# A change to a kernel

A Trainium2 kernel in Tile for eight cores. Each change is traced through the code before it is run; then its result is given, and at the end why.

## The inputs

From the reference program:

~~~python
kernel_name = 'mk_xattn_ffn_d1_seqx_r4_634a4f'
~~~

The reference program's inputs, by name, type and shape, before any split over the cores:

~~~text
x: bfloat16 [8, 256, 512]
ctx_2048: bfloat16 [8, 256, 512]
L0_xattn_time_decay: bfloat16 [512]
L0_xattn_time_first: bfloat16 [512]
L0_ffn_gate_weight: bfloat16 [64, 512]
L0_ffn_Wg: bfloat16 [64, 352, 512]
L0_ffn_Wu: bfloat16 [64, 352, 512]
L0_ffn_Wd: bfloat16 [64, 512, 352]
L0_ffn_Sg: bfloat16 [704, 512]
L0_ffn_Su: bfloat16 [704, 512]
L0_ffn_Sd: bfloat16 [512, 704]
~~~

## The kernel

This version passes the check below.

~~~python
import numpy as np
from concourse import mybir
import concourse.bass as bass
from concourse.kernels.custom_comms.mesh import tile_mesh_einops_device
from concourse.libnrt import PhysicalAddress
from concourse.replica_groups import get_dma_mask_from_physical, logical_to_physical_core_id
bf = mybir.dt.bfloat16
f32 = mybir.dt.float32
i32 = mybir.dt.int32
u32 = mybir.dt.uint32
A = mybir.AluOpType
AF = mybir.ActivationFunctionType
AX = mybir.AxisListType
E8 = ("core_a", "core_b", "hbm")
RG = [list(range(8))]
NEG = -1e38
NT = 2048
DUM = 192
def input_shard_spec():
    return {
        "x": (E8, None, None),
        "ctx_2048": (E8, None, None),
        "L0_ffn_Wg": (E8, None, None),
        "L0_ffn_Wu": (E8, None, None),
        "L0_ffn_Wd": (E8, None, None),
    }
def _const_table():
    r = np.arange(128)
    R, e, h = r // 16, (r // 2) % 8, r % 2
    j = 2 * R + h
    mprev = ((e[:, None] == e[None, :]) & (j[:, None] < j[None, :])).astype(np.float32)
    esel = (e[:, None] == np.arange(8)[None, :]).astype(np.float32)
    cols = np.stack([e * 4096.0, np.where(j == 15, (e + 1) * 4096.0, 0.0), j * 1.0], 1)
    q = np.arange(16)
    p = (q[None, :] % 2) * 96 + r[:, None]
    m191 = (p == 191).astype(np.float32)
    sdum = np.where(m191 > 0, NT + DUM - 1, 0)
    return np.concatenate([mprev, esel, cols, p, m191, sdum, 1 - m191], 1).astype(np.float32)
def kernel(tc, ins, outs):
    nc = tc.nc
    x, ctx = ins["x"], ins["ctx_2048"]
    Wg, Wu, Wd = ins["L0_ffn_Wg"], ins["L0_ffn_Wu"], ins["L0_ffn_Wd"]
    Sg, Su, Sd = ins["L0_ffn_Sg"], ins["L0_ffn_Su"], ins["L0_ffn_Sd"]
    gate, td, tf = ins["L0_ffn_gate_weight"], ins["L0_xattn_time_decay"], ins["L0_xattn_time_first"]
    out = outs[0]
    V, S, G, PE = nc.vector, nc.scalar, nc.gpsimd, nc.tensor
    with (
        tc.tile_pool(name="c", bufs=1) as cp,
        tc.tile_pool(name="w", bufs=1) as wp,
        tc.tile_pool(name="dram", bufs=1, space=bass.MemoryType.DRAM) as dp,
        tc.tile_pool(name="ps", bufs=1, space=bass.MemoryType.PSUM) as pp,
        tc.tile_pool(name="r", bufs=2) as rp,
    ):
        kpc = tc.tile_pool(name="k", bufs=1)
        kp = kpc.__enter__()
        def ps(tag, bufs, shape, dt=f32):
            return pp.tile(shape, dt, tag=tag, bufs=bufs, name=f"ps{tag}")
        def after(later, earlier):
            tc.add_manual_dep(later if isinstance(later, mybir.Instruction) else later.ins, earlier.ins.name,
                              mybir.DependencyInfo(mybir.DependencyClass.NoSync, mybir.DependencyReason.DATA), reason="queue order")
        def exchange(out_ap, in_ap, stream, behind=None, trail=None, sizes=None, **pattern):
            with tc.collective(replica_groups=RG, shared_outs=[out_ap], sems=1, stream=stream) as cc:
                if behind is not None:
                    after(cc.barrier_signals[0], behind)
                inc = cc.remote_dma_broadcast_einops(out_ap, in_ap, remote_sem=cc.sems[0], sizes=sizes, **pattern)
                if trail is not None:
                    after(cc.triggers[-1], trail)
                cc.wait_inc(cc.sems[0], inc, acquire=[out_ap])
            return cc.triggers[-1]
        class Queue:
            gate = last = None
            def group(self):
                self.gate = self.last
            def _put(self, i):
                if self.gate is not None:
                    after(i, self.gate)
                self.last = i
                return i
            def matmul(self, *a, **k):
                return self._put(nc.tensor.matmul(*a, **k))
            def transpose(self, *a, **k):
                return self._put(nc.tensor.transpose(*a, **k))
        PQ = Queue()
        PA = lambda shape, dt=f32: ps("A", 3, shape, dt)
        PT = lambda shape, dt=f32: ps("T", 1, shape, dt)
        PL = lambda shape, dt=f32: ps("L", 2, shape, dt)
        PO = lambda shape, dt=f32: ps("O", 2, shape, dt)
        S.preload_act_table_set("natural_log_exp_and_others")
        xT = cp.tile([128, 4, 256], bf, name="xT")
        vT = cp.tile([128, 4, 256], bf, name="vT")
        gTb = cp.tile([128, 4, 64], bf, name="gTb")
        nc.sync.dma_start_transpose(out=xT[:], in_=x[0, :, :])
        nc.sync.dma_start_transpose(out=vT[:], in_=ctx[0, :, :])
        nc.sync.dma_start_transpose(out=gTb[:], in_=gate[:, :])
        wu8 = cp.tile([8, 128], bf, name="wu8")
        S.dma_start(out=wu8[0:4, :], in_=td.rearrange("(k p) -> k p", p=128))
        S.dma_start(out=wu8[4:8, :], in_=tf.rearrange("(k p) -> k p", p=128))
        tab = nc.inline_tensor(_const_table(), name="xconst")
        NCOL = 128 + 8 + 3 + 64
        ct = cp.tile([128, NCOL], f32, name="ct")
        S.dma_start(out=ct[:], in_=tab[:, :])
        esel, ecol = ct[:, 128:136], ct[:, 136:139]
        pcon, m191, sdum, n191 = (ct[0:96, 139 + 16 * i:155 + 16 * i] for i in range(4))
        ones = cp.tile([128, 128], bf, name="ones")
        V.memset(ones[:], 1.0)
        onem = cp.tile([128, 128], bf, name="onem")
        V.memset(onem[:], 1.0 / 512)
        ident = cp.tile([128, 128], bf, name="ident")
        G.affine_select(out=ident[:], in_=ones[:], compare_op=A.is_equal, fill=0.0, base=0, pattern=[[-1, 128]], channel_multiplier=1)
        triu = cp.tile([128, 128], bf, name="triu")
        G.affine_select(out=triu[:], in_=ones[:], compare_op=A.is_ge, fill=0.0, base=0, pattern=[[1, 128]], channel_multiplier=-1)
        rho = cp.tile([128, 8, 192], f32, name="rho")
        G.iota(rho[:], pattern=[[4096, 8], [1, 192]], base=0, channel_multiplier=0, allow_small_or_imprecise_dtypes=True)
        mprev = cp.tile([128, 128], bf, name="mprev")
        V.tensor_copy(out=mprev[:], in_=ct[:, 0:128])
        eselb = cp.tile([128, 8], bf, name="eselb")
        V.tensor_copy(out=eselb[:], in_=esel)
        epsT = cp.tile([128, 1], f32, name="epsT")
        V.memset(epsT[:], 1e-5)
        yp = dp.tile([NT + DUM, 512], bf, name="yp")
        old = dp.tile([8, 512], bf, name="old")
        hd = dp.tile([NT + DUM, 512], bf, name="hd")
        sgT = wp.tile([128, 4, 704], bf, name="sgT")
        suT = wp.tile([128, 4, 704], bf, name="suT")
        sdT = wp.tile([128, 6, 512], bf, name="sdT")
        nc.sync.dma_start_transpose(out=sgT[:], in_=Sg[:, :])
        nc.sync.dma_start_transpose(out=suT[:], in_=Su[:, :])
        nc.sync.dma_start_transpose(out=sdT[:, 0:5, :], in_=Sd[:, 0:640])
        nc.sync.dma_start_transpose(out=sdT[:, 5:6, :], in_=Sd[:, 576:704])
        wgT = [wp.tile([128, 4, 2, 352], bf, name=f"wg{e}") for e in range(4)]
        wuT = [wp.tile([128, 4, 2, 352], bf, name=f"wu{e}") for e in range(4)]
        wdT = [wp.tile([128, 3, 2, 512], bf, name=f"wd{e}") for e in range(4)]
        load_chain = []
        def load_pair(i, behind=None):
            es = slice(2 * i, 2 * i + 2)
            wd = Wd[es].rearrange("e c m -> (e c) m")
            for dst, src in ((wgT[i][:].rearrange("p k e m -> p k (e m)"), Wg[es].rearrange("e m c -> (e m) c")),
                             (wuT[i][:].rearrange("p k e m -> p k (e m)"), Wu[es].rearrange("e m c -> (e m) c")),
                             (wdT[i][:, 0:2].rearrange("p k e c -> p k (e c)"), wd[:, 0:256]),
                             (wdT[i][:, 2:3].rearrange("p k e c -> p k (e c)"), wd[:, 224:352])):
                load = nc.sync.dma_start_transpose(out=dst, in_=src)
                if load_chain:
                    after(load, load_chain[-1])
                load_chain.append(load)
                if behind is not None and not (i == 2 and len(load_chain) == 9):
                    tc.add_manual_dep(load.ins, behind.ins.name, mybir.DependencyInfo(mybir.DependencyClass.Sync, mybir.DependencyReason.DATA),
                                      reason="the first gathers go ahead of the remaining weights")
        load_pair(0)
        load_pair(1)
        zt = cp.tile([128, 1024], bf, name="zt")
        V.memset(zt[:], 0.0)
        nc.sync.dma_start(out=yp[0:NT, :].rearrange("(i p k) c -> p i (k c)", p=128, k=2), in_=zt[:].unsqueeze(1).to_broadcast([128, 8, 1024]))
        nc.sync.dma_start(out=yp[NT:NT + DUM, :].rearrange("(p k) c -> p (k c)", p=96), in_=zt[0:96, :])
        nc.sync.dma_start(out=hd[NT:NT + DUM, :].rearrange("(p k) c -> p (k c)", p=96), in_=zt[0:96, :])
        wups = PL([128, 8], bf)
        PE.transpose(wups[:], wu8[:], ident[0:8, 0:8])
        wu = cp.tile([128, 8], f32, name="wu")
        S.activation(out=wu[:, 4:8], in_=wups[:, 4:8], func=AF.Copy)
        nw = cp.tile([128, 4], f32, name="nw")
        S.activation(out=nw[:], in_=wups[:, 0:4], func=AF.Exp)
        S.activation(out=wu[:, 0:4], in_=nw[:], func=AF.Copy, scale=-1.0)
        nu = cp.tile([128, 4], f32, name="nu")
        S.activation(out=nu[:], in_=wups[:, 4:8], func=AF.Copy, scale=-1.0)
        kk = kp.tile([128, 4, 256], f32, name="kk")
        xc = kp.tile([128, 4, 256], f32, name="xc")
        sq = kp.tile([128, 4, 256], bf, name="sq")
        rs = kp.tile([128, 256], f32, name="rs")
        mp = PA([128, 256])
        for k in range(4):
            PE.matmul(mp[:], lhsT=onem[:], rhs=xT[:, k, :], start=(k == 0), stop=(k == 3))
        vp = PA([128, 256])
        for k in range(4):
            V.tensor_tensor(out=xc[:, k, :], in0=xT[:, k, :], in1=mp[:], op=A.subtract)
            S.activation(out=sq[:, k, :], in_=xc[:, k, :], func=AF.Square)
            PE.matmul(vp[:], lhsT=onem[:], rhs=sq[:, k, :], start=(k == 0), stop=(k == 3))
        S.activation(out=rs[:], in_=vp[:], func=AF.Ln, bias=epsT[:])
        S.activation(out=rs[:], in_=rs[:], func=AF.Exp, scale=-0.5)
        for k in range(4):
            V.tensor_tensor(out=kk[:, k, :], in0=xc[:, k, :], in1=rs[:], op=A.mult)
        gmp = PL([128, 64])
        for k in range(4):
            PE.matmul(gmp[:], lhsT=onem[:], rhs=gTb[:, k, :], start=(k == 0), stop=(k == 3))
        gc = kp.tile([128, 4, 64], f32, name="gc")
        V.tensor_tensor(out=gc[:], in0=gTb[:], in1=gmp[:].unsqueeze(1).to_broadcast([128, 4, 64]), op=A.subtract)
        ghi = cp.tile([128, 4, 64], bf, name="ghi")
        G.tensor_copy(out=ghi[:], in_=gc[:])
        glo = cp.tile([128, 4, 64], bf, name="glo")
        G.tensor_tensor(out=glo[:], in0=gc[:], in1=ghi[:], op=A.subtract)
        Pp = kp.tile([128, 4, 257], f32, name="Pp")
        Ap = kp.tile([128, 4, 257], f32, name="Ap")
        Bp = kp.tile([128, 4, 257], f32, name="Bp")
        G.memset(Pp[:, :, 0:1], NEG)
        G.memset(Ap[:, :, 0:1], 0.0)
        G.memset(Bp[:, :, 0:1], 0.0)
        x1 = kp.tile([128, 4, 256], f32, name="x1")
        x1b = cp.tile([128, 4, 256], bf, name="x1b")
        x1l = kp.tile([128, 4, 256], bf, name="x1l")
        lgp = PA([128, 2, 64])
        mp2 = PA([128, 256])
        for c in range(4):
            V.tensor_tensor_scan(out=Pp[:, c, 1:257], data0=wu[:, c:c + 1].to_broadcast([128, 256]), data1=kk[:, c, :], initial=NEG, op0=A.add, op1=A.max)
        for c in range(4):
            nw_c, u_c, nu_c = nw[:, c:c + 1], wu[:, 4 + c:5 + c], nu[:, c:c + 1]
            T = lambda nm: rp.tile([128, 256], f32, name=nm, bufs=3)
            s_, dec, d2, e1, e2, ev, n2, den = (T(n) for n in ("s_", "dec", "d2", "e1", "e2", "ev", "n2", "den"))
            G.tensor_tensor(out=s_[:], in0=kk[:, c, :], in1=Pp[:, c, 0:256], op=A.subtract)
            S.activation(out=dec[:], in_=s_[:], func=AF.Relu, bias=nw_c)
            S.activation(out=dec[:], in_=dec[:], func=AF.Exp, scale=-1.0)
            V.tensor_scalar(out=d2[:], in0=s_[:], scalar1=nw_c, scalar2=0.0, op0=A.add, op1=A.min)
            S.activation(out=d2[:], in_=d2[:], func=AF.Exp)
            S.activation(out=e1[:], in_=s_[:], func=AF.Relu, bias=u_c)
            S.activation(out=e1[:], in_=e1[:], func=AF.Exp, scale=-1.0)
            S.activation(out=e2[:], in_=s_[:], func=AF.Relu, bias=nu_c, scale=-1.0)
            S.activation(out=e2[:], in_=e2[:], func=AF.Exp, scale=-1.0)
            V.tensor_tensor_scan(out=Bp[:, c, 1:257], data0=dec[:], data1=d2[:], initial=0.0, op0=A.mult, op1=A.add)
            V.tensor_tensor(out=ev[:], in0=d2[:], in1=vT[:, c, :], op=A.mult)
            V.tensor_tensor_scan(out=Ap[:, c, 1:257], data0=dec[:], data1=ev[:], initial=0.0, op0=A.mult, op1=A.add)
            G.tensor_tensor(out=den[:], in0=e1[:], in1=Bp[:, c, 0:256], op=A.mult)
            G.tensor_tensor(out=den[:], in0=den[:], in1=e2[:], op=A.add)
            S.activation(out=den[:], in_=den[:], func=AF.Ln)
            S.activation(out=den[:], in_=den[:], func=AF.Exp, scale=-1.0)
            wkv_pool = G.tensor_tensor(out=n2[:], in0=e2[:], in1=vT[:, c, :], op=A.mult)
            V.tensor_tensor(out=e1[:], in0=e1[:], in1=Ap[:, c, 0:256], op=A.mult)
            V.tensor_tensor(out=n2[:], in0=n2[:], in1=e1[:], op=A.add)
            V.tensor_tensor(out=n2[:], in0=n2[:], in1=den[:], op=A.mult)
            V.tensor_tensor(out=x1[:, c, :], in0=n2[:], in1=xT[:, c, :], op=A.add)
            S.activation(out=x1b[:, c, :], in_=x1[:, c, :], func=AF.Copy)
            (V if c == 3 else G).tensor_tensor(out=x1l[:, c, :], in0=x1[:, c, :], in1=x1b[:, c, :], op=A.subtract)
            PE.matmul(mp2[:], lhsT=onem[:], rhs=x1b[:, c, :], start=(c == 0), stop=(c == 3))
            for a, b in ((x1b, ghi), (x1b, glo), (x1l, ghi)):
                for t in range(2):
                    PE.matmul(lgp[:, t, :], lhsT=a[:, c, t * 128:(t + 1) * 128], rhs=b[:, c, :], start=(c == 0 and b is ghi and a is x1b and t == 0), stop=(c == 3 and a is x1l and t == 1))
        xc2, sq2 = xc, sq
        vp2 = PA([128, 256])
        vtp = PL([128, 2])
        for k in range(4):
            V.tensor_tensor(out=xc2[:, k, :], in0=x1[:, k, :], in1=mp2[:], op=A.subtract)
            S.activation(out=sq2[:, k, :], in_=xc2[:, k, :], func=AF.Square)
            PE.matmul(vp2[:], lhsT=onem[:], rhs=sq2[:, k, :], start=(k == 0), stop=(k == 3))
        for t in range(2):
            for k in range(4):
                PE.matmul(vtp[:, t:t + 1], lhsT=sq2[:, k, t * 128:(t + 1) * 128], rhs=onem[:, 0:1], start=(k == 0), stop=(k == 3))
        rst = kp.tile([128, 2], f32, name="rst")
        S.activation(out=rst[:], in_=vtp[:], func=AF.Ln, bias=epsT[:])
        S.activation(out=rst[:], in_=rst[:], func=AF.Exp, scale=-0.5)
        rs2 = kp.tile([128, 256], f32, name="rs2")
        S.activation(out=rs2[:], in_=vp2[:], func=AF.Ln, bias=epsT[:])
        S.activation(out=rs2[:], in_=rs2[:], func=AF.Exp, scale=-0.5)
        gm = kp.tile([128, 2, 8], f32, name="gm")
        V.tensor_reduce(out=gm[:].rearrange("p t g -> p (t g)"), in_=lgp[:].rearrange("p t (g e) -> p (t g) e", e=8), axis=AX.X, op=A.max)
        g8 = kp.tile([128, 2, 8], f32, name="g8")
        for t in range(2):
            V.max(out=g8[:, t, :], in_=gm[:, t, :])
        pen = kp.tile([128, 2, 8], f32, name="pen")
        V.tensor_tensor(out=pen[:], in0=gm[:], in1=g8[:, :, 2:3].to_broadcast([128, 2, 8]), op=A.is_ge)
        V.tensor_scalar(out=pen[:], in0=pen[:], scalar1=-1.0, scalar2=1e30, op0=A.add, op1=A.mult)
        ml = kp.tile([128, 2, 64], f32, name="ml")
        V.tensor_tensor(out=ml[:].rearrange("p t (g e) -> p (t g) e", e=8), in0=lgp[:].rearrange("p t (g e) -> p (t g) e", e=8),
                        in1=pen[:].rearrange("p t g -> p (t g)").unsqueeze(2).to_broadcast([128, 16, 8]), op=A.add)
        m8 = kp.tile([128, 2, 8], f32, name="m8")
        for t in range(2):
            V.max(out=m8[:, t, :], in_=ml[:, t, :])
        sel = kp.tile([128, 2, 64], bf, name="sel")
        V.tensor_tensor(out=sel[:], in0=ml[:], in1=m8[:, :, 5:6].to_broadcast([128, 2, 64]), op=A.is_ge)
        nb = kp.tile([128, 2], f32, name="nb")
        nb_op = V.scalar_tensor_tensor(out=nb[:], in0=g8[:, :, 0], scalar=-1.0, in1=rst[:], op0=A.mult, op1=A.mult)
        ex = kp.tile([128, 2, 64], f32, name="ex")
        den_s = kp.tile([128, 2], f32, name="den_s")
        for t in range(2):
            S.activation(out=ex[:, t, :], in_=lgp[:, t, :], func=AF.Exp, scale=rst[:, t:t + 1], bias=nb[:, t:t + 1], accum_out=den_s[:, t:t + 1])
        V.reciprocal(out=den_s[:], in_=den_s[:])
        wsel = kp.tile([128, 2, 64], bf, name="wsel")
        for t in range(2):
            ws_op = V.scalar_tensor_tensor(out=wsel[:, t, :], in0=ex[:, t, :], scalar=den_s[:, t:t + 1], in1=sel[:, t, :], op0=A.mult, op1=A.mult)
        lwp = PO([64, 2, 256])
        for t in range(2):
            PQ.matmul(lwp[:, t, 0:128], lhsT=sel[:, t, :], rhs=triu[:], start=True, stop=True)
            PQ.matmul(lwp[:, t, 128:256], lhsT=wsel[:, t, :], rhs=ident[:], start=True, stop=True)
        LW = cp.tile([64, 2, 256], bf, name="LW")
        lw_dve = V.tensor_copy(out=LW[:, 0, :], in_=lwp[:, 0, :])
        lw_act = S.activation(out=LW[:, 1, :], in_=lwp[:, 1, :], func=AF.Copy)
        X = cp.tile([128, 260], bf, name="X")
        w_sent = exchange(X[:, 0:256], LW[:], "w", behind=wkv_pool, rearrange="R (S e) h f -> S (R e h) f")
        hb = cp.tile([128, 4, 256], bf, name="hb")
        for k in range(4):
            h_op = (G if k == 1 else V).tensor_tensor(out=hb[:, k, :], in0=xc2[:, k, :], in1=rs2[:], op=A.mult)
            if k != 1:
                after(h_op, nb_op)
        htok = cp.tile([128, 2, 512], bf, name="htok")
        for t in range(2):
            tp = (PT if t else PO)([128, 512], bf)
            for k in range(4):
                PQ.transpose(tp[:, k * 128:(k + 1) * 128], hb[:, k, t * 128:(t + 1) * 128], ident[:])
            if t == 0:
                late_act = S.activation(out=htok[:, t, :], in_=tp[:], func=AF.Copy)
                after(late_act, lw_act)
            else:
                after(V.tensor_copy(out=htok[:, t, :], in_=tp[:]), lw_dve)
        exchange(hd[0:NT, :].rearrange("(R k p) f -> R k p f", R=8, k=2), htok[:], "h", behind=wkv_pool, trail=w_sent, repeat="R p k f -> S R k p f")
        kpc.__exit__(None, None, None)
        lpc = tc.tile_pool(name="late", bufs=1, reuse_waits="tile")
        lt = lpc.__enter__()
        sact = cp.tile([128, 6, 256], bf, name="sact")
        base = cp.tile([128, 2, 512], f32, name="base")
        def shared_in(c):
            PQ.group()
            m0 = c * 128 if c < 5 else 576
            gu = PA([128, 2, 256])
            for i, wt in enumerate((sgT, suT)):
                for k in range(4):
                    PQ.matmul(gu[:, i, :], lhsT=wt[:, k, m0:m0 + 128], rhs=hb[:, k, :], start=(k == 0), stop=(k == 3))
            sg = rp.tile([128, 256], bf, name="sg")
            after(S.activation(out=sg[:], in_=gu[:, 0, :], func=AF.Silu), late_act)
            su = rp.tile([128, 256], bf, name="su")
            S.activation(out=su[:], in_=gu[:, 1, :], func=AF.Copy)
            G.tensor_tensor(out=sact[:, c, :], in0=su[:], in1=sg[:], op=A.mult)
        outs_ps = {}
        def shared_out(t, cs=range(6)):
            PQ.group()
            if 0 in cs:
                outs_ps[t] = PO([128, 512])
            o = outs_ps[t]
            tok = slice(t * 128, (t + 1) * 128)
            for c in cs:
                lo = 64 if c == 5 else 0
                PQ.matmul(o[:], lhsT=sact[lo:128, c, tok], rhs=sdT[lo:128, c, :], start=(c == 0), stop=False)
            if 5 in cs:
                for k in range(4):
                    PQ.matmul(o[:, k * 128:(k + 1) * 128], lhsT=x1b[:, k, tok], rhs=ident[:], start=False, stop=(k == 3))
                S.activation(out=base[:, t, :], in_=o[:], func=AF.Copy)
        shared_in(0)
        shared_in(1)
        cnt = cp.tile([128, 1], f32, name="cnt")
        V.tensor_copy(out=cnt[:], in_=X[:, 127:128])
        cps = PT([128, 16])
        PQ.group()
        PQ.matmul(cps[:, 0:1], lhsT=mprev[:], rhs=X[:, 127:128], start=True, stop=True)
        PQ.matmul(cps[:, 8:16], lhsT=X[:, 127:128].to_broadcast([128, 128]), rhs=eselb[:], start=True, stop=True)
        ab = cp.tile([128, 2], f32, name="ab")
        V.tensor_tensor(out=ab[:, 0:1], in0=cps[:, 0:1], in1=ecol[:, 0:1], op=A.add)
        V.tensor_scalar(out=ab[:, 1:2], in0=ab[:, 0:1], scalar1=cnt[:], scalar2=ecol[:, 1:2], op0=A.add, op1=A.max)
        nem = cp.tile([128, 8], f32, name="nem")
        V.tensor_scalar(out=nem[:], in0=cps[:, 8:16], scalar1=-1.0, scalar2=191.0, op0=A.add, op1=A.max)
        V.scalar_tensor_tensor(out=rho[:, :, 191], in0=nem[:], scalar=-191.0, in1=rho[:, :, 191], op0=A.add, op1=A.add)
        V.tensor_scalar(out=X[:, 256:257], in0=cps[:, 0:1], scalar1=-1.0, scalar2=None, op0=A.mult)
        V.scalar_tensor_tensor(out=X[:, 257:258], in0=cps[:, 0:1], scalar=-1.0, in1=X[:, 256:257], op0=A.mult, op1=A.subtract)
        V.tensor_copy(out=X[:, 258:259], in_=ecol[:, 2:3])
        pst = cp.tile([96, 16], f32, name="pst")
        V.tensor_tensor(out=pst[:].rearrange("p (e h) -> p e h", h=2), in0=m191.rearrange("p (e h) -> p e h", h=2),
                        in1=nem[0:96, :].unsqueeze(2).to_broadcast([96, 8, 2]), op=A.mult)
        V.tensor_tensor(out=pst[:], in0=pst[:], in1=pcon, op=A.max)
        thr = cp.tile([128, 1], f32, name="thr")
        V.tensor_scalar(out=thr[:], in0=cps[:, 0:1], scalar1=-1.0, scalar2=192.0, op0=A.mult, op1=A.add)
        oh = cp.tile([128, 8, 192], bf, name="oh")
        tokf = cp.tile([96, 16], f32, name="tokf")
        wsl = cp.tile([96, 16], f32, name="wsl")
        pl = cp.tile([96, 16], f32, name="pl")
        idg = cp.tile([96, 16], i32, name="idg")
        ids = cp.tile([96, 16], i32, name="ids")
        tmp = cp.tile([96, 16], f32, name="tmp")
        chain = []
        def lists(e0, e1):
            es, gs, n = slice(e0, e1), slice(2 * e0, 2 * e1), e1 - e0
            qs = range(2 * e0, 2 * e1)
            ga = rp.tile([128, 2, 192], bf, name="ga")
            first = V.tensor_scalar(out=ga[:, 0:n, :], in0=rho[:, es, :], scalar1=ab[:, 0:1], scalar2=None, op0=A.is_ge)
            if chain:
                after(first, chain[-1])
            chain.append(first)
            V.scalar_tensor_tensor(out=oh[:, es, :], in0=rho[:, es, :], scalar=ab[:, 1:2], in1=ga[:, 0:n, :], op0=A.is_lt, op1=A.mult)
            yield
            lhs = lambda q: oh[:, q // 2, (q % 2) * 96:(q % 2) * 96 + 96]
            sp = PL([96, 4, 4])
            PQ.group()
            for i, q in enumerate(qs):
                PQ.matmul(sp[:, i, 0:3], lhsT=lhs(q), rhs=X[:, 256:259], start=True, stop=True)
            found = V.scalar_tensor_tensor(out=pl[:, gs], in0=sp[:, 0:2 * n, 0], scalar=1.0, in1=pst[:, gs], op0=A.add, op1=A.add)
            after(found, chain[-1])
            V.tensor_tensor(out=pl[:, gs], in0=pl[:, gs], in1=sp[:, 0:2 * n, 1], op=A.add)
            V.tensor_scalar(out=tokf[:, gs], in0=sp[:, 0:2 * n, 2], scalar1=128.0, scalar2=None, op0=A.mult)
            lps = []
            for q0 in range(2 * e0, 2 * e1, 2):
                if q0 > 2 * e0:
                    yield
                    PQ.group()
                lp = PL([96, 2, 256])
                lw = rp.tile([96, 2, 128], f32, name="lw")
                for i in range(2):
                    PQ.matmul(lp[:, i, :], lhsT=lhs(q0 + i), rhs=X[:, 0:256], start=True, stop=True)
                for i in range(2):
                    qc = slice(q0 + i, q0 + i + 1)
                    j1 = rp.tile([96, 128], bf, name="j1")
                    V.tensor_scalar(out=j1[:], in0=lp[:, i, 0:128], scalar1=pl[:, qc], scalar2=0.0, op0=A.is_lt, op1=A.add, accum_out=tmp[:, qc])
                S.activation(out=lw[:], in_=lp[:, :, 128:256], func=AF.Copy)
                lps.append((q0, lp, lw))
            V.tensor_tensor(out=tokf[:, gs], in0=tokf[:, gs], in1=tmp[:, gs], op=A.add)
            V.scalar_tensor_tensor(out=tmp[:, gs], in0=tokf[:, gs], scalar=float(NT), in1=pcon[:, gs], op0=A.is_ge, op1=A.mult)
            V.tensor_tensor(out=tokf[:, gs], in0=tokf[:, gs], in1=tmp[:, gs], op=A.add)
            chain.append(V.tensor_copy(out=idg[:, gs], in_=tokf[:, gs]))
            for q0, lp, lw in lps:
                for i in range(2):
                    qc = slice(q0 + i, q0 + i + 1)
                    j2 = rp.tile([96, 128], bf, name="j2")
                    V.scalar_tensor_tensor(out=j2[:], in0=lp[:, i, 0:128], scalar=pl[:, qc], in1=lw[:, i, :], op0=A.is_equal, op1=A.mult, accum_out=wsl[:, qc])
            V.tensor_tensor(out=wsl[:, gs], in0=wsl[:, gs], in1=m191[:, gs], op=A.max)
            V.tensor_tensor(out=tmp[:, gs], in0=tokf[:, gs], in1=n191[:, gs], op=A.mult)
            V.tensor_tensor(out=ids[:, gs], in0=tmp[:, gs], in1=sdum[:, gs], op=A.add)
            yield
        shared_in(2)
        l01 = lists(0, 2)
        next(l01), next(l01)
        shared_in(3)
        next(l01)
        shared_in(4)
        shared_in(5)
        l23 = lists(2, 4)
        next(l23)
        shared_out(0)
        next(l23)
        shared_out(1, range(0, 2))
        next(l23)
        shared_out(1, range(2, 6))
        gts, bts = {}, {}
        def gather(e):
            gts[e] = []
            for q in (2 * e, 2 * e + 1):
                gt = rp.tile([96, 512], bf, name="gt", bufs=8)
                got = G.indirect_dma_start(out=gt[:], out_offset=None, in_=hd[:, :],
                                           in_offset=bass.IndirectOffsetOnAxis(ap=idg[:, q:q + 1].bitcast(u32), axis=0))
                gts[e].append(gt)
            return got
        def turn(e, behind=None):
            PQ.group()
            bt_ps = PT([128, 4, 192], bf)
            for hh, gt in enumerate(gts.pop(e)):
                for k in range(4):
                    PQ.transpose(bt_ps[:, k, hh * 96:(hh + 1) * 96], gt[:, k * 128:(k + 1) * 128], ident[0:96, 0:96])
            bts[e] = rp.tile([128, 4, 192], bf, name="bt")
            copy = V.tensor_copy(out=bts[e][:], in_=bt_ps[:])
            if behind is not None:
                after(copy, behind)
            chain.append(copy)
        prev = []
        every = [lt.tile([128, 7, 256], bf, name=f"every{i}") for i in range(4)]
        mark = cp.tile([1, 1], f32, name="mark")
        for e in range(4):
            got = gather(e)
            if e == 1:
                marked = G.memset(mark[:], 0.0)
                after(marked, got)
            elif e == 2:
                after(got, marked)
        for i in (2, 3):
            load_pair(i, marked)
        turn(0)
        for e in range(8):
            if e in (0, 2):
                ls = lists(e + 4, e + 6)
                next(ls)
            wg, wu_, wd = (w[e // 2][:, :, e % 2, :] for w in (wgT, wuT, wdT))
            bt = bts.pop(e)
            act = rp.tile([128, 3, 192], bf, name="act")
            sgl = rp.tile([128, 3, 192], bf, name="sgl")
            PQ.group()
            g01, u01, gu2 = PA([128, 2, 192]), PA([128, 2, 192]), PA([128, 2, 192])
            for dst, wt in ((g01, wg), (u01, wu_)):
                for c in range(2):
                    for k in range(4):
                        PQ.matmul(dst[:, c, :], lhsT=wt[:, k, c * 128:(c + 1) * 128], rhs=bt[:, k, :], start=(k == 0), stop=(k == 3))
            for i, wt in enumerate((wg, wu_)):
                for k in range(4):
                    PQ.matmul(gu2[:, i, :], lhsT=wt[:, k, 224:352], rhs=bt[:, k, :], start=(k == 0), stop=(k == 3))
            S.activation(out=sgl[:, 0:2, :], in_=g01[:], func=AF.Silu)
            V.tensor_tensor(out=act[:, 0:2, :], in0=u01[:], in1=sgl[:, 0:2, :], op=A.mult)
            S.activation(out=sgl[:, 2, :], in_=gu2[:, 0, :], func=AF.Silu)
            gated = V.tensor_tensor(out=act[:, 2, :], in0=gu2[:, 1, :], in1=sgl[:, 2, :], op=A.mult)
            if e < 7:
                turn(e + 1, gated)
            if e in (0, 2):
                next(ls)
            PQ.group()
            if 0 < e < 5:
                gather(e + 3)
            cur = []
            for hh in range(2):
                q = 2 * e + hh
                o = PO([96, 512])
                hs = slice(hh * 96, (hh + 1) * 96)
                PQ.matmul(o[:], lhsT=act[:, 0, hs], rhs=wd[:, 0, :], start=True, stop=False)
                PQ.matmul(o[:], lhsT=act[0:96, 1, hs], rhs=wd[0:96, 1, :], start=False, stop=False)
                PQ.matmul(o[:], lhsT=act[:, 2, hs], rhs=wd[:, 2, :], start=False, stop=True)
                ot = rp.tile([96, 512], bf, name="ot", bufs=6)
                if e < 7 or hh == 0:
                    S.activation(out=ot[:], in_=o[:], func=AF.Copy, scale=wsl[:, q:q + 1])
                else:
                    V.tensor_scalar(out=ot[:], in0=o[:], scalar1=wsl[:, q:q + 1], scalar2=None, op0=A.mult)
                if hh == 1:
                    nc.sync.dma_start(out=old[e:e + 1, :], in_=ot[95:96, :])
                sc = G.indirect_dma_start(out=yp[:, :], out_offset=bass.IndirectOffsetOnAxis(ap=ids[:, q:q + 1].bitcast(u32), axis=0),
                                          in_=ot[:], in_offset=None, compute_op=A.add)
                if hh == 1:
                    tc.declare_no_dep(sc.ins, first.ins, reason="the two halves of one expert's slots hold distinct rows")
                first = sc
                for p in prev:
                    tc.add_manual_dep(sc.ins, p.ins.name, mybir.DependencyInfo(mybir.DependencyClass.Sync, mybir.DependencyReason.DATA),
                                      reason="the experts' rows add up one expert after the other")
                cur.append(sc)
            prev = cur
            if e == 5:
                late = sc
            if e in (0, 2):
                next(ls)
            if 2 <= e < 6:
                after(V.memset(every[e - 2][:, 0:4, :], 0.0), gated)
                after(V.memset(every[e - 2][:, 4:7, :], 0.0), gated)
        th = cp.tile([64, 2], f32, name="th")
        exchange(th[:], thr[:], "w", behind=late, sizes={"h": 2, "e": 8}, rearrange="G (S e h) f -> S (G e) (h f)")
        ovf = cp.tile([64, 2, 128], bf, name="ovf")
        for t in range(2):
            V.scalar_tensor_tensor(out=ovf[:, t, :], in0=LW[:, t, 0:128], scalar=th[:, t:t + 1], in1=LW[:, t, 128:256], op0=A.is_ge, op1=A.mult)
        ypv = yp[0:NT, :].rearrange("(S k p) (h c) -> k h S p c", S=8, k=2, h=2)
        ov = out.rearrange("r (k p) (h c) -> k h p r c", p=128, h=2)
        ol = cp.tile([64, 512], bf, name="ol")
        ys = [lt.tile([128, 8, 256], bf, name=f"ys{i}") for i in range(4)]
        warm_ps = PA([128, 512])
        def warm(n):
            PQ.group()
            for _ in range(n):
                PQ.matmul(warm_ps[:], lhsT=ident[:], rhs=zt[:, 0:512], start=True, stop=True)
            PQ.group()
        warm(26)
        fin = [cp.tile([128, 256], bf, name=f"fin{i}") for i in range(4)]
        with tc.collective(replica_groups=RG, shared_outs=[ol[:]] + [t[:] for t in ys + every], sems=9, stream="y") as cc:
            after(cc.barrier_signals[0], late)
            part, done, home = cc.sems[0:4], cc.sems[4], cc.sems[5:9]
            def send(i):
                return cc.remote_dma_broadcast_einops(ys[i][:], ypv[i // 2, i % 2], remote_sem=part[i], local_sem=done, rearrange="R S p c -> S p R c")
            inc_ol = cc.remote_dma_broadcast_einops(ol[:], old[:, :], remote_sem=part[0], local_sem=done, repeat="R e c -> S (R e) c")
            incs = [send(i) for i in range(4)]
            for i in range(4):
                if i == 0:
                    cc.wait_inc(part[0], inc_ol + incs[0], acquire=[ol[:], ys[0][:]])
                else:
                    cc.wait_inc(part[i], incs[i], acquire=[ys[i][:]])
                t, h = i // 2, i % 2
                cs = slice(h * 256, (h + 1) * 256)
                o = PO([128, 256])
                for r in range(8):
                    PQ.matmul(o[:], lhsT=ident[:], rhs=ys[i][:, r, :], start=(r == 0), stop=False)
                PQ.matmul(o[:], lhsT=ovf[:, t, :], rhs=ol[:, cs], start=False, stop=True)
                V.tensor_tensor(out=fin[i][:], in0=o[:], in1=base[:, t, cs], op=A.add)
                for arm in tc.SwitchCoreId([mybir.EngineType.Pool]):
                    me = arm.logical % 8
                    phys = lambda r: logical_to_physical_core_id(arm.logical - me + r, arm.node_id_4)
                    root = phys(0)
                    pa = PhysicalAddress.from_phys(root, node_id=arm.node_id_4)
                    if me:
                        cc.remote_dma(every[i][:, me - 1, :], fin[i][:], remote_sem=home[i], pid=pa.pnc, routing_id=pa.rid,
                                      dma_engine_mask=get_dma_mask_from_physical(arm.pa.phys, root))
                    else:
                        n = sum(bin(get_dma_mask_from_physical(phys(r), root)).count("1") for r in range(1, 8))
                        cc.wait_inc(home[i], n, acquire=[every[i][:]])
            cc.wait_inc(done, 5 * nc.gpsimd.remote_dma_broadcast_local_sem_inc, acquire_for_writing=[old[:, :], yp[0:NT, :]], block_collective=True)
        with tc.If(nc.sync.partition_id() == 0):
            own = lambda i: nc.sync.dma_start(out=ov[i // 2, i % 2][:, 0, :], in_=fin[i][:])
            for i in range(3):
                own(i)
            for i in range(4):
                nc.sync.dma_start(out=ov[i // 2, i % 2][:, 1:8, :], in_=every[i][:])
                if i == 0:
                    own(3)
        lpc.__exit__(None, None, None)
~~~

## The check

Each version is built for the chip and then run in the instruction-level simulator with its race detector on. The run must end, and the outputs must be finite and agree with the reference within bounds. A version can fail by a data race, a semaphore race, a deadlock, NaN or inf, wrong values, a read of memory that it has not written, or a refusal by the build. The simulator fills memory that was never written with NaN and refuses most reads of bytes that still belong to an earlier tile. Tile gives a tile its slot at its first write; tiles of one tag take their slots in the order in which the code first writes them, while other ready work may be reordered; a deadlock over slots is found when the kernel is built. The race detector takes semaphore waits and drains, with what follows from them, as order. Queue order serves between TensorE's matmuls and transposes, except in the row-tile case below; on another engine it does not order a compute instruction's write after an earlier compute instruction's read, whatever the distance. It also counts as data races, when nothing orders them, two engines on one PSUM bank and 32-partition quadrant, reads included; two matmuls from different row tiles of one tiling mode into one bank and quadrant; and two Pool instructions in which different Q7 cores both read or both write the same 16 partitions, the cores being counted from each operand's start partition. A wait on an engine's compute instruction covers its earlier compute instructions. Most reads of SBUF or PSUM bytes last written under another tensor's name are refused, padding included.

## Change 1, to the kernel above

~~~diff
--- before.py
+++ after.py
@@ -16,6 +16,13 @@
 NEG = -1e38
 NT = 2048
 DUM = 192
+WKV_ORDER = (
+        "kk1G kk2V kk0G P2V s2V P0V kk3G f2r2A s0G P3V dm2V P1V dr2A f22A f1r0V dm0V f1r2A d22A de2A s3G s1V B2V f2r0A n2a2G "
+        "d20A dr0A dm3V f20A de0A dm1V ev2G f12A As2V dr1A d23A ev0G As0V de1A d21A f10A B0V f1r1A n2a0G den2G dn22V ev1V ev3G "
+        "ln2A f11A ex2A dr3A f2r1A t10V t12G n2b2G de3A den0V f21A B1V dn20G f1r3A ln0A n2c2G As1V den1V x12V f13A n2b0G ex0A "
+        "f2r3A n2a1G B3V dn21V As3V den3V t11G f23A n2c0G ln1A n2b1V x10V t13V ex1A n2c1V x1b2A dn23G n2a3G x1l2V x11G x1b0A "
+        "x1b1G mm2P x1l1G n2b3V x1l0V mm0P ln3A ex3A n2c3V x13V mm1P x1b3V x1l3V mm3P "
+)
 def input_shard_spec():
     return {
         "x": (E8, None, None),
@@ -112,9 +119,9 @@
         rho = cp.tile([128, 8, 192], f32, name="rho")
         G.iota(rho[:], pattern=[[4096, 8], [1, 192]], base=0, channel_multiplier=0, allow_small_or_imprecise_dtypes=True)
         mprev = cp.tile([128, 128], bf, name="mprev")
-        V.tensor_copy(out=mprev[:], in_=ct[:, 0:128])
+        G.tensor_copy(out=mprev[:], in_=ct[:, 0:128])
         eselb = cp.tile([128, 8], bf, name="eselb")
-        V.tensor_copy(out=eselb[:], in_=esel)
+        G.tensor_copy(out=eselb[:], in_=esel)
         epsT = cp.tile([128, 1], f32, name="epsT")
         V.memset(epsT[:], 1e-5)
         yp = dp.tile([NT + DUM, 512], bf, name="yp")
@@ -152,40 +159,47 @@
         nc.sync.dma_start(out=yp[0:NT, :].rearrange("(i p k) c -> p i (k c)", p=128, k=2), in_=zt[:].unsqueeze(1).to_broadcast([128, 8, 1024]))
         nc.sync.dma_start(out=yp[NT:NT + DUM, :].rearrange("(p k) c -> p (k c)", p=96), in_=zt[0:96, :])
         nc.sync.dma_start(out=hd[NT:NT + DUM, :].rearrange("(p k) c -> p (k c)", p=96), in_=zt[0:96, :])
-        wups = PL([128, 8], bf)
-        PE.transpose(wups[:], wu8[:], ident[0:8, 0:8])
-        wu = cp.tile([128, 8], f32, name="wu")
-        S.activation(out=wu[:, 4:8], in_=wups[:, 4:8], func=AF.Copy)
-        nw = cp.tile([128, 4], f32, name="nw")
-        S.activation(out=nw[:], in_=wups[:, 0:4], func=AF.Exp)
-        S.activation(out=wu[:, 0:4], in_=nw[:], func=AF.Copy, scale=-1.0)
-        nu = cp.tile([128, 4], f32, name="nu")
-        S.activation(out=nu[:], in_=wups[:, 4:8], func=AF.Copy, scale=-1.0)
+        class Line:
+            def __init__(self):
+                self.last = None
+            def __call__(self, i):
+                if self.last is not None:
+                    after(i, self.last)
+                self.last = i
+                return i
+        vq, sq_, gq, pq = Line(), Line(), Line(), Line()
         kk = kp.tile([128, 4, 256], f32, name="kk")
         xc = kp.tile([128, 4, 256], f32, name="xc")
         sq = kp.tile([128, 4, 256], bf, name="sq")
         rs = kp.tile([128, 256], f32, name="rs")
         mp = PA([128, 256])
         for k in range(4):
-            PE.matmul(mp[:], lhsT=onem[:], rhs=xT[:, k, :], start=(k == 0), stop=(k == 3))
+            pq(PE.matmul(mp[:], lhsT=onem[:], rhs=xT[:, k, :], start=(k == 0), stop=(k == 3)))
+        wups = PL([128, 8], bf)
+        pq(PE.transpose(wups[:], wu8[:], ident[0:8, 0:8]))
+        wu = cp.tile([128, 8], f32, name="wu")
+        nw = cp.tile([128, 4], f32, name="nw")
+        nu = cp.tile([128, 4], f32, name="nu")
+        gmp = PL([128, 64])
+        for k in range(4):
+            pq(PE.matmul(gmp[:], lhsT=onem[:], rhs=gTb[:, k, :], start=(k == 0), stop=(k == 3)))
         vp = PA([128, 256])
         for k in range(4):
-            V.tensor_tensor(out=xc[:, k, :], in0=xT[:, k, :], in1=mp[:], op=A.subtract)
-            S.activation(out=sq[:, k, :], in_=xc[:, k, :], func=AF.Square)
-            PE.matmul(vp[:], lhsT=onem[:], rhs=sq[:, k, :], start=(k == 0), stop=(k == 3))
-        S.activation(out=rs[:], in_=vp[:], func=AF.Ln, bias=epsT[:])
-        S.activation(out=rs[:], in_=rs[:], func=AF.Exp, scale=-0.5)
-        for k in range(4):
-            V.tensor_tensor(out=kk[:, k, :], in0=xc[:, k, :], in1=rs[:], op=A.mult)
-        gmp = PL([128, 64])
-        for k in range(4):
-            PE.matmul(gmp[:], lhsT=onem[:], rhs=gTb[:, k, :], start=(k == 0), stop=(k == 3))
+            vq(V.tensor_tensor(out=xc[:, k, :], in0=xT[:, k, :], in1=mp[:], op=A.subtract))
+            sq_(S.activation(out=sq[:, k, :], in_=xc[:, k, :], func=AF.Square))
+            pq(PE.matmul(vp[:], lhsT=onem[:], rhs=sq[:, k, :], start=(k == 0), stop=(k == 3)))
         gc = kp.tile([128, 4, 64], f32, name="gc")
-        V.tensor_tensor(out=gc[:], in0=gTb[:], in1=gmp[:].unsqueeze(1).to_broadcast([128, 4, 64]), op=A.subtract)
+        vq(V.tensor_tensor(out=gc[:], in0=gTb[:], in1=gmp[:].unsqueeze(1).to_broadcast([128, 4, 64]), op=A.subtract))
         ghi = cp.tile([128, 4, 64], bf, name="ghi")
-        G.tensor_copy(out=ghi[:], in_=gc[:])
+        gq(G.tensor_copy(out=ghi[:], in_=gc[:]))
         glo = cp.tile([128, 4, 64], bf, name="glo")
-        G.tensor_tensor(out=glo[:], in0=gc[:], in1=ghi[:], op=A.subtract)
+        gq(G.tensor_tensor(out=glo[:], in0=gc[:], in1=ghi[:], op=A.subtract))
+        sq_(S.activation(out=wu[:, 4:8], in_=wups[:, 4:8], func=AF.Copy))
+        sq_(S.activation(out=nw[:], in_=wups[:, 0:4], func=AF.Exp))
+        sq_(S.activation(out=nu[:], in_=wups[:, 4:8], func=AF.Copy, scale=-1.0))
+        sq_(S.activation(out=wu[:, 0:4], in_=nw[:], func=AF.Copy, scale=-1.0))
+        sq_(S.activation(out=rs[:], in_=vp[:], func=AF.Ln, bias=epsT[:]))
+        sq_(S.activation(out=rs[:], in_=rs[:], func=AF.Exp, scale=-0.5))
         Pp = kp.tile([128, 4, 257], f32, name="Pp")
         Ap = kp.tile([128, 4, 257], f32, name="Ap")
         Bp = kp.tile([128, 4, 257], f32, name="Bp")
@@ -197,55 +211,103 @@
         x1l = kp.tile([128, 4, 256], bf, name="x1l")
         lgp = PA([128, 2, 64])
         mp2 = PA([128, 256])
+        names = ("dec", "d2", "e1", "e2", "ev", "n2")
+        tmps = [{nm: kp.tile([128, 256], f32, name=f"w{nm}{c}")[:] for nm in names} for c in range(4)]
         for c in range(4):
-            V.tensor_tensor_scan(out=Pp[:, c, 1:257], data0=wu[:, c:c + 1].to_broadcast([128, 256]), data1=kk[:, c, :], initial=NEG, op0=A.add, op1=A.max)
-        for c in range(4):
-            nw_c, u_c, nu_c = nw[:, c:c + 1], wu[:, 4 + c:5 + c], nu[:, c:c + 1]
-            T = lambda nm: rp.tile([128, 256], f32, name=nm, bufs=3)
-            s_, dec, d2, e1, e2, ev, n2, den = (T(n) for n in ("s_", "dec", "d2", "e1", "e2", "ev", "n2", "den"))
-            G.tensor_tensor(out=s_[:], in0=kk[:, c, :], in1=Pp[:, c, 0:256], op=A.subtract)
-            S.activation(out=dec[:], in_=s_[:], func=AF.Relu, bias=nw_c)
-            S.activation(out=dec[:], in_=dec[:], func=AF.Exp, scale=-1.0)
-            V.tensor_scalar(out=d2[:], in0=s_[:], scalar1=nw_c, scalar2=0.0, op0=A.add, op1=A.min)
-            S.activation(out=d2[:], in_=d2[:], func=AF.Exp)
-            S.activation(out=e1[:], in_=s_[:], func=AF.Relu, bias=u_c)
-            S.activation(out=e1[:], in_=e1[:], func=AF.Exp, scale=-1.0)
-            S.activation(out=e2[:], in_=s_[:], func=AF.Relu, bias=nu_c, scale=-1.0)
-            S.activation(out=e2[:], in_=e2[:], func=AF.Exp, scale=-1.0)
-            V.tensor_tensor_scan(out=Bp[:, c, 1:257], data0=dec[:], data1=d2[:], initial=0.0, op0=A.mult, op1=A.add)
-            V.tensor_tensor(out=ev[:], in0=d2[:], in1=vT[:, c, :], op=A.mult)
-            V.tensor_tensor_scan(out=Ap[:, c, 1:257], data0=dec[:], data1=ev[:], initial=0.0, op0=A.mult, op1=A.add)
-            G.tensor_tensor(out=den[:], in0=e1[:], in1=Bp[:, c, 0:256], op=A.mult)
-            G.tensor_tensor(out=den[:], in0=den[:], in1=e2[:], op=A.add)
-            S.activation(out=den[:], in_=den[:], func=AF.Ln)
-            S.activation(out=den[:], in_=den[:], func=AF.Exp, scale=-1.0)
-            wkv_pool = G.tensor_tensor(out=n2[:], in0=e2[:], in1=vT[:, c, :], op=A.mult)
-            V.tensor_tensor(out=e1[:], in0=e1[:], in1=Ap[:, c, 0:256], op=A.mult)
-            V.tensor_tensor(out=n2[:], in0=n2[:], in1=e1[:], op=A.add)
-            V.tensor_tensor(out=n2[:], in0=n2[:], in1=den[:], op=A.mult)
-            V.tensor_tensor(out=x1[:, c, :], in0=n2[:], in1=xT[:, c, :], op=A.add)
-            S.activation(out=x1b[:, c, :], in_=x1[:, c, :], func=AF.Copy)
-            (V if c == 3 else G).tensor_tensor(out=x1l[:, c, :], in0=x1[:, c, :], in1=x1b[:, c, :], op=A.subtract)
-            PE.matmul(mp2[:], lhsT=onem[:], rhs=x1b[:, c, :], start=(c == 0), stop=(c == 3))
+            tmps[c]["s"], tmps[c]["den"] = kk[:, c, :], xc[:, c, :]
+        chunks_done = []
+        def stage(op, c, eng):
+            t = tmps[c]
+            nw_c, u_c, nu_c, w_c = nw[:, c:c + 1], wu[:, 4 + c:5 + c], nu[:, c:c + 1], wu[:, c:c + 1]
+            P0, A0, B0 = Pp[:, c, 0:256], Ap[:, c, 0:256], Bp[:, c, 0:256]
+            vc = vT[:, c, :]
+            E = {"V": V, "A": S, "G": G, "P": PE}[eng]
+            def relu(out, bias, flip, flip_bias):
+                if eng == "A":
+                    return S.activation(out=out, in_=t["s"], func=AF.Relu, bias=flip_bias if flip else bias, scale=-1.0 if flip else 1.0)
+                return V.tensor_scalar(out=out, in0=t["s"], scalar1=bias, scalar2=0.0, op0=A.add, op1=A.min if flip else A.max)
+            def tt(out, a, b, o):
+                return E.tensor_tensor(out=out, in0=a, in1=b, op=o)
+            def ex(out, a, scale):
+                return S.activation(out=out, in_=a, func=AF.Exp, scale=scale)
+            if op == "kk":
+                return tt(kk[:, c, :], xc[:, c, :], rs[:], A.mult)
+            if op == "P":
+                return V.tensor_tensor_scan(out=Pp[:, c, 1:257], data0=w_c.to_broadcast([128, 256]), data1=kk[:, c, :], initial=NEG, op0=A.add, op1=A.max)
+            if op == "s":
+                return tt(t["s"], kk[:, c, :], P0, A.subtract)
+            if op == "dr":
+                return relu(t["dec"], nw_c, False, None)
+            if op == "de":
+                return ex(t["dec"], t["dec"], -1.0)
+            if op == "dm":
+                return E.tensor_scalar(out=t["d2"], in0=t["s"], scalar1=nw_c, scalar2=0.0, op0=A.add, op1=A.min)
+            if op == "d2":
+                return ex(t["d2"], t["d2"], 1.0)
+            if op == "f1r":
+                return relu(t["e1"], u_c, False, None)
+            if op == "f1":
+                return ex(t["e1"], t["e1"], -1.0)
+            if op == "f2r":
+                t["flip"] = eng == "A"
+                return relu(t["e2"], u_c, True, nu_c)
+            if op == "f2":
+                return ex(t["e2"], t["e2"], -1.0 if t["flip"] else 1.0)
+            if op == "B":
+                return V.tensor_tensor_scan(out=Bp[:, c, 1:257], data0=t["dec"], data1=t["d2"], initial=0.0, op0=A.mult, op1=A.add)
+            if op == "ev":
+                return tt(t["ev"], t["d2"], vc, A.mult)
+            if op == "As":
+                return V.tensor_tensor_scan(out=Ap[:, c, 1:257], data0=t["dec"], data1=t["ev"], initial=0.0, op0=A.mult, op1=A.add)
+            if op == "den":
+                return tt(t["den"], t["e1"], B0, A.mult)
+            if op == "dn2":
+                return tt(t["den"], t["den"], t["e2"], A.add)
+            if op == "ln":
+                return S.activation(out=t["den"], in_=t["den"], func=AF.Ln)
+            if op == "ex":
+                return ex(t["den"], t["den"], -1.0)
+            if op == "n2a":
+                return tt(t["n2"], t["e2"], vc, A.mult)
+            if op == "t1":
+                return tt(t["ev"], t["e1"], A0, A.mult)
+            if op == "n2b":
+                return tt(t["n2"], t["n2"], t["ev"], A.add)
+            if op == "n2c":
+                return tt(t["n2"], t["n2"], t["den"], A.mult)
+            if op == "x1":
+                return tt(x1[:, c, :], t["n2"], xT[:, c, :], A.add)
+            if op == "x1b":
+                return S.activation(out=x1b[:, c, :], in_=x1[:, c, :], func=AF.Copy) if eng == "A" else E.tensor_copy(out=x1b[:, c, :], in_=x1[:, c, :])
+            if op == "x1l":
+                return tt(x1l[:, c, :], x1[:, c, :], x1b[:, c, :], A.subtract)
+            first, last = not chunks_done, len(chunks_done) == 3
+            chunks_done.append(c)
+            pq(PE.matmul(mp2[:], lhsT=onem[:], rhs=x1b[:, c, :], start=first, stop=last))
             for a, b in ((x1b, ghi), (x1b, glo), (x1l, ghi)):
-                for t in range(2):
-                    PE.matmul(lgp[:, t, :], lhsT=a[:, c, t * 128:(t + 1) * 128], rhs=b[:, c, :], start=(c == 0 and b is ghi and a is x1b and t == 0), stop=(c == 3 and a is x1l and t == 1))
+                for tt_ in range(2):
+                    i = pq(PE.matmul(lgp[:, tt_, :], lhsT=a[:, c, tt_ * 128:(tt_ + 1) * 128], rhs=b[:, c, :],
+                                     start=(first and b is ghi and a is x1b and tt_ == 0), stop=(last and a is x1l and tt_ == 1)))
+            return i
+        lines = {"V": vq, "A": sq_, "G": gq, "P": pq}
+        for word in WKV_ORDER.split():
+            lines[word[-1]](stage(word[:-2], int(word[-2]), word[-1]))
+        wkv_pool = gq.last
         xc2, sq2 = xc, sq
         vp2 = PA([128, 256])
         vtp = PL([128, 2])
         for k in range(4):
-            V.tensor_tensor(out=xc2[:, k, :], in0=x1[:, k, :], in1=mp2[:], op=A.subtract)
-            S.activation(out=sq2[:, k, :], in_=xc2[:, k, :], func=AF.Square)
-            PE.matmul(vp2[:], lhsT=onem[:], rhs=sq2[:, k, :], start=(k == 0), stop=(k == 3))
-        for t in range(2):
-            for k in range(4):
-                PE.matmul(vtp[:, t:t + 1], lhsT=sq2[:, k, t * 128:(t + 1) * 128], rhs=onem[:, 0:1], start=(k == 0), stop=(k == 3))
+            vq(V.tensor_tensor(out=xc2[:, k, :], in0=x1[:, k, :], in1=mp2[:], op=A.subtract))
+        for n, k in enumerate(range(4)):
+            sq_(S.activation(out=sq2[:, k, :], in_=xc2[:, k, :], func=AF.Square))
+            for t in range(2):
+                pq(PE.matmul(vtp[:, t:t + 1], lhsT=sq2[:, k, t * 128:(t + 1) * 128], rhs=onem[:, 0:1], start=(n == 0 and t == 0), stop=(n == 3 and t == 1)))
+            pq(PE.matmul(vp2[:], lhsT=onem[:], rhs=sq2[:, k, :], start=(n == 0), stop=(n == 3)))
         rst = kp.tile([128, 2], f32, name="rst")
-        S.activation(out=rst[:], in_=vtp[:], func=AF.Ln, bias=epsT[:])
-        S.activation(out=rst[:], in_=rst[:], func=AF.Exp, scale=-0.5)
+        sq_(S.activation(out=rst[:], in_=vtp[:], func=AF.Ln, bias=epsT[:]))
         rs2 = kp.tile([128, 256], f32, name="rs2")
-        S.activation(out=rs2[:], in_=vp2[:], func=AF.Ln, bias=epsT[:])
-        S.activation(out=rs2[:], in_=rs2[:], func=AF.Exp, scale=-0.5)
+        sq_(S.activation(out=rs2[:], in_=vp2[:], func=AF.Ln, bias=epsT[:]))
+        sq_(S.activation(out=rst[:], in_=rst[:], func=AF.Exp, scale=-0.5))
         gm = kp.tile([128, 2, 8], f32, name="gm")
         V.tensor_reduce(out=gm[:].rearrange("p t g -> p (t g)"), in_=lgp[:].rearrange("p t (g e) -> p (t g) e", e=8), axis=AX.X, op=A.max)
         g8 = kp.tile([128, 2, 8], f32, name="g8")
@@ -267,7 +329,9 @@
         ex = kp.tile([128, 2, 64], f32, name="ex")
         den_s = kp.tile([128, 2], f32, name="den_s")
         for t in range(2):
-            S.activation(out=ex[:, t, :], in_=lgp[:, t, :], func=AF.Exp, scale=rst[:, t:t + 1], bias=nb[:, t:t + 1], accum_out=den_s[:, t:t + 1])
+            sq_(S.activation(out=ex[:, t, :], in_=lgp[:, t, :], func=AF.Exp, scale=rst[:, t:t + 1], bias=nb[:, t:t + 1], accum_out=den_s[:, t:t + 1]))
+            if t == 0:
+                sq_(S.activation(out=rs2[:], in_=rs2[:], func=AF.Exp, scale=-0.5))
         V.reciprocal(out=den_s[:], in_=den_s[:])
         wsel = kp.tile([128, 2, 64], bf, name="wsel")
         for t in range(2):
@@ -344,7 +408,7 @@
         V.scalar_tensor_tensor(out=rho[:, :, 191], in0=nem[:], scalar=-191.0, in1=rho[:, :, 191], op0=A.add, op1=A.add)
         V.tensor_scalar(out=X[:, 256:257], in0=cps[:, 0:1], scalar1=-1.0, scalar2=None, op0=A.mult)
         V.scalar_tensor_tensor(out=X[:, 257:258], in0=cps[:, 0:1], scalar=-1.0, in1=X[:, 256:257], op0=A.mult, op1=A.subtract)
-        V.tensor_copy(out=X[:, 258:259], in_=ecol[:, 2:3])
+        G.tensor_copy(out=X[:, 258:259], in_=ecol[:, 2:3])
         pst = cp.tile([96, 16], f32, name="pst")
         V.tensor_tensor(out=pst[:].rearrange("p (e h) -> p e h", h=2), in0=m191.rearrange("p (e h) -> p e h", h=2),
                         in1=nem[0:96, :].unsqueeze(2).to_broadcast([96, 8, 2]), op=A.mult)
~~~

### Trace

1. The diff, hunk by hunk.
 a. A module string `WKV_ORDER`, words of the form op+chunk+engine.
 b. `mprev` and `eselb` are copied from `ct` on Pool instead of Vector.
 c. A `Line` class makes four NoSync chains. The `wups` transpose moves behind the `mp` matmuls; `gmp` moves ahead of `vp`; the `wu/nw/nu` activations move behind the squares.
 d. The per-chunk WKV loop becomes `stage()`, driven by the string. Temporaries leave `rp` (8 names, bufs 3) for `kp` (6 names × 4); `s` aliases `kk[:, c]`, `den` aliases `xc[:, c]`, and the `e1*A` product goes into `ev`. `mp2`/`lgp` start and stop follow `chunks_done`.
 e. The `vtp` matmuls interleave over k and t with one start. The `rs2` Exp moves behind the first softmax Exp.
 f. `X[:, 258:259]` is written by Pool.

2. Parsing. `word[:-2]`, `int(word[-2])`, `word[-1]`: "d22A" gives d2, 2, A; "f1r0V" gives f1r, 0, V; "dn22V" gives dn2, 2, V; "x1b1G" gives x1b, 1, G. "mm2P" matches no `if` and reaches the matmul tail. Every other op has a branch.

3. Is any word written before its producer? Tile derives dependencies from program order, so a misplaced word would read unwritten or old bytes.
 Chunk 2 (first): kk, P, s, f2r, dm, dr, f2, f1r, d2, de, B, n2a, ev, f1, As, den, dn2, ln, ex, t1, n2b, n2c, x1, x1b, x1l, mm. Checks: B follows de and d2; As follows ev; den follows f1 and B; t1 follows As.
 Chunk 0: kk, P, s, f1r, dm, f2r, d2, dr, f2, de, ev, As, f1, B, n2a, t1, den, dn2, ln, n2b, ex, n2c, x1, x1b, x1l, mm. As needs de and ev, both earlier; t1 needs f1 and As, both earlier.
 Chunk 1: kk, P, s, dm, dr, de, d2, f1r, ev, f1, f2r, f2, B, As, den, n2a, dn2, t1, ln, n2b, ex, n2c, x1, x1b, x1l, mm. `n2b1V` follows `t11G` and `n2a1G`.
 Chunk 3 (last): kk, P, s, dm, d2, ev, dr, de, f1r, f1, f2r, B, As, den, f2, t1, dn2, n2a, n2b, ln, ex, n2c, x1, x1b, x1l, mm. `dn23G` follows `f23A`.
 All 26 ops occur once per chunk, and each producer precedes its reader.

4. Do the aliases destroy live values? `s` overwrites `kk[:, c]` after the P scan, the last reader of kk; s also reads that scan's output, so the order is also a true data dependency. `den` overwrites `xc[:, c]`, last read by `kk`, which is earlier for every chunk. `t1` overwrites `ev` after As read it. Formerly `e1` was overwritten by the product; now `e1` survives, so `den0V` after `t10V` still reads the exponential. `xc2` writes `xc` after all n2c words. No value is lost.

5. Is the arithmetic unchanged? `dr` is Relu(s+nw) on ACT. `f1r0V` is max(s+u, 0), the same as Relu with bias u, then Exp with scale −1. All four f2r words carry A, so `t["flip"]` is True: Relu(−s−u) with bias nu, then scale −1.0, as before. d2 is min(s+nw, 0), then Exp with scale 1. The numerator sums the same two products. Values agree up to summation order.

6. Engine legality. Every G word (kk, s, ev, n2a, n2b, n2c, den, dn2, t1, x1, x1b, x1l) has SBUF operands only. The Trainium skill's PSUM page bars Pool from PSUM; `mp`, `mp2` and `lgp` are read by V and S only. `ct` is SBUF, so the new Pool copies are legal. All these operands start at partition 0, so each Q7 core keeps its own 16 partitions.

7. Space. Removed from `rp`: 8 × 3 × 1024 = 24576 bytes per partition. Added to `kp`: 6 × 4 × 1024 = 24576. The early total is unchanged. `late` takes 4 × 3584 + 4 × 4096 = 30720 where `kp` was, and `kp` is now larger. Names such as `wd20`, `we12`, `we21` are distinct within `kp`, so no tag is shared.

8. PSUM slots. Tag A, 3 slots, in write order: mp, vp, mp2, lgp, vp2. lgp takes a slot freed by the xc subtractions and vp2 one freed by the `rs` Ln, all earlier in program order. Tag L, 2 slots: wups, gmp, vtp. vtp takes a slot freed by either of the first two: wups' after the four ACT reads, which sit in `sq_` ahead of the `rs` Ln, or gmp's after the `gc` subtraction. Could the chains close a cycle? Each `after(i, self.last)` edge points to an earlier emitted instruction, and each slot wait is on an earlier reader. With all edges pointing backwards in program order, no cycle exists.

9. Written-bits. `mp2` and `lgp`: chunk order is 2, 0, 1, 3, so `first` holds at mm2 and `last` at mm3. For lgp, one start at t=0 clears the bank; t=1's first write finds the bit clear and overwrites. `vtp`: n=0, t=0 starts; n=0, t=1 has start False at a different column, whose bit that start just cleared, so it overwrites. At n=1 both add, and n=3, t=1 stops. Would t=1 inherit an old sum from `wups` in that bank? The PSUM page says `first_mm` clears the whole 2 KiB bank over the quadrants written, here all 128 partitions. The columns hold correct sums.

10. The moved statistics. `rst` Ln and Exp are emitted before `nb` and the softmax. `rs2` Ln precedes its Exp, which is emitted after ex at t=0 and before `hb` reads `rs2`. All consumers follow in program order.

11. PSUM sharing between engines. `lgp` is read by Vector (gm, ml) and by ACT (ex); the softmax Exp is still emitted after those Vector reads, and Tile serializes same-bank pairs. `wups` is read by ACT only, `gmp` by V only, `vtp` by ACT only. No new pair arises.

12. `X[:, 258:259]` on Pool. Its bytes 516–517 are disjoint from V's columns 256–257 and from the exchange's 0:256. The `sp` matmuls read `X[:, 256:259]` and are emitted later, so they wait on both engines. `wkv_pool = gq.last` is the `x1l1G` instruction, on Pool as before, and is emitted before the exchange that names it.

13. Could a NoSync chain edge displace a true wait, for instance between `P2V` and `s2V`, adjacent on Vector with a real read-after-write? The vector page says same-engine read-after-write needs a semaphore. Tile tracks RAW, WAR and WAW itself, and the manual edge is recorded as an additional ordering. How the two merge on one pair lies outside the printed lines; nothing printed shows the edge removing a wait.

14. Weighing. No producer is misplaced, no alias clobbers live data, no slot cycle exists, and the space is equal. The riskiest access is `s` written over `kk[:, c]`; its line `return tt(t["s"], kk[:, c, :], P0, A.subtract)` reads the scan's own output, which closes it. The residual risk is the merging in step 13, and a router tie shifted by summation order. The forecast is a pass.

Verdict before the run: it passes the check (chance of passing: 84 in 100).

### Result

The version passed the check.

## Why change 1 passed

A near version produced NaN or inf:

~~~text
concourse.bass_interp.WorkerFailure: Worker process crashed during simulation: 1 (exit code 1), 2 (exit code 1), 3 (exit code 1), 4 (exit code 1), 5 (exit code 1), 6 (exit code 1), 7 (exit code 1), 8 (exit code 1)
Worker 1 raised bass_rust.NonfiniteError: dt.float32@xc_175_set:[[1024, 128], [1, 256]]_acted has 10947 nan elements, 33.4075927734375%
(The other workers' errors are in this exception's `raised`, and on stderr.)
~~~

From that version to this one:

~~~diff
--- before.py
+++ after.py
@@ -271,7 +271,7 @@
                 return tt(t["n2"], t["e2"], vc, A.mult)
             if op == "t1":
-                return tt(t["e1"], t["e1"], A0, A.mult)
+                return tt(t["ev"], t["e1"], A0, A.mult)
             if op == "n2b":
-                return tt(t["n2"], t["n2"], t["e1"], A.add)
+                return tt(t["n2"], t["n2"], t["ev"], A.add)
             if op == "n2c":
                 return tt(t["n2"], t["n2"], t["den"], A.mult)
~~~

The tightest place is chunk 0. `WKV_ORDER` puts `t10V` before `den0V`, so the product with `A0` is formed before the denominator reads `e1`.

The line that keeps it right is `return tt(t["ev"], t["e1"], A0, A.mult)`. It puts the product into `ev`, already consumed by `As0V`, and `n2b` adds `t["ev"]`. `den0V` then reads `e1` as an exponential. With `Bp` built from exponentials and `e2` positive, the argument of `Ln` is positive.

The near version wrote the product over `e1`. `den0V` would then form e1·A0·B0, and `dn20G` adds `e2`. `Ap` sums the signed `vT`, so the result can be negative, and `Ln` of a negative number is NaN. The message names `xc`, which `den` aliases, over one [128, 256] slice, 32768 elements, 10947 of them NaN. The instruction is likely `ln0A`: in chunks 1, 2 and 3 `den` precedes `t1`.

The kernel before the change also overwrote `e1`; there every chunk wrote `den` first. The deciding rule comes from the code: program order fixes which value a reused buffer gives.

The trace in hindsight. The forecast was right. Step 4 decided it: "now `e1` survives, so `den0V` after `t10V` still reads the exponential" is the very difference from the near version; step 3's order for chunk 0 supports it.

Step 8, "after the four ACT reads", is false: three activations read `wups`; the fourth, `wu[:, 0:4]`, reads `nw`. The slot conclusion stands.

Step 4, "the P scan, the last reader of kk", is false: `s` itself reads `kk[:, c, :]`, in place, and is the last reader.

Step 14 ranked `s` over `kk` as riskiest; the near failure shows `t1` before `den0V` was tighter.

Step 13 rested on unprinted builder behaviour; the pass settles that the chains lose no needed wait in the simulator, and that routing stays within bounds. Chip timing: not run.

To carry over. When a per-chunk sequence is reordered by a table, check for each in-place temporary, chunk by chunk, that every reader of the old value precedes the overwriting word, as `den0V` against `t10V` here.
